# A change to a kernel

A Trainium2 kernel in raw Bass. Each change is traced through the code before it is run; then its result is given, and at the end why.

## The inputs

The reference program's inputs, by name, type and shape:

~~~text
x: float32 [32, 128, 128]
cond_1024: float32 [32, 128]
fside_Bx1x1024x16_0: float32 [32, 1, 128, 16]
itok_B_14_1018: int32 [32]
L0_cond_W_f: float32 [128, 128]
L0_cond_b_f: float32 [128]
L0_cond_W_i: float32 [128, 128]
L0_cond_b_i: float32 [128]
L0_cond_W_h: float32 [128, 128]
L0_cond_b_h: float32 [128]
L1_cond_W_router: float32 [8, 256]
L1_cond_router_bias: float32 [8]
L1_cond_s_w1: float32 [2, 256, 128]
L1_cond_s_w3: float32 [2, 256, 128]
L1_cond_s_w2: float32 [2, 128, 256]
L1_cond_r_w1: float32 [8, 128, 128]
L1_cond_r_w2: float32 [8, 128, 128]
L2_cond_W: float32 [128, 128]
L2_cond_fc_bias: float32 [128]
~~~

## The kernel

This version passes the check below. Parts that the changes do not touch are left out, as marked.

~~~python
import concourse.bass as bass
from concourse import mybir
from contextlib import ExitStack
B, S, D = 32, 128, 128
R = 16
E = 8
SHARED = 2
GB = 4
N = GB * S
GROUPS = B // GB
PAD = S + 1
EPS = 1e-8
KEEP = 0.8
BIG = 3.0e38
SU = SHARED * 2
NH = 6
HALF = N // 2
KEPT = 128
MIDDLE = (2, 3, 4, 5)
NM = len(MIDDLE)
APART = 4
WF, WI, WH = 0, 1, 2
W1, W3, WR = 0, SU, 2 * SU
UPS = 2 * SU + E
X_CHUNKS = ((0, 1), (1, 2), (2, 3), (3, GROUPS))
TILE = 32
COND, BIASES, ROUTER = 0, B, B + 4
ROUTE_BIAS = ROUTER + 2 * TILE
INDEX = ROUTE_BIAS + E
RANK = INDEX + 2
SMALL = RANK + E
GATE_STEPS = 23
SETUP_STEPS = 8
def build(nc, xT, small_in, vT, uD, itok, gatesT, s1T, s3T, s2T, r1T, r2T, wlT, outT):
    F32, F32R, I32 = mybir.dt.float32, mybir.dt.float32r, mybir.dt.int32
    ALU, ACT, AX = mybir.AluOpType, mybir.ActivationFunctionType, mybir.AxisListType
    gate_dram = nc.dram_tensor("gate_dram", [GROUPS, TILE, N], F32, kind="Internal").ap()
    with ExitStack() as ctx:
        def sb(name, shape, dt=F32):
            return ctx.enter_context(nc.sbuf_tensor(name, shape, dt))
        def sem(name):
            return ctx.enter_context(nc.semaphore(name))
        w_gate = sb("w_gate", [128, 3, 128])
        w_raw = sb("w_raw", [128, UPS, 128])
        w_hi = sb("w_hi", [128, UPS, 128], F32R)
        w_lo = sb("w_lo", [128, UPS, 128], F32R)
        w_down = sb("w_down", [128, SU + E, 128])
        w_gate_hi = sb("w_gate_hi", [128, 3, 128], F32R)
        w_gate_lo = sb("w_gate_lo", [128, 3, 128], F32R)
        x_hi = sb("x_hi", [128, N], F32R)
        x_lo = sb("x_lo", [128, N], F32R)
        down_hi = sb("down_hi", [128, NM, 128], F32R)
        down_lo = sb("down_lo", [128, NM, 128], F32R)
        w_lin = sb("w_lin", [128, 2 * S])
        small = sb("small", [128, SMALL])
        router = small[:, ROUTER:ROUTER + 2 * TILE].rearrange("p (h e) -> p h e", h=2)
        cond = small[:, COND:COND + B]
        biases = small[:, BIASES:BIASES + 4]
        route_bias = small[:, ROUTE_BIAS:ROUTE_BIAS + E]
        rank = small[:, RANK:RANK + E]
        index = small[:, INDEX:INDEX + 2]
        eps_col = sb("eps_col", [128, 1])
        ones = sb("ones", [128, 128])
        scan_mask = sb("scan_mask", [128, GB * PAD])
        tok_i = sb("tok_i", [128, B], I32)
        tok_f = sb("tok_f", [128, B])
        keep = sb("keep", [128, B])
        all_zero = sb("all_zero", [128, B])
        hit_a = sb("hit_a", [128, B])
        hit_b = sb("hit_b", [128, B])
        gain = sb("gain", [128, B])
        bias2 = sb("bias2", [128, B])
        route_cond = sb("route_cond", [128, GROUPS])
# ... lines 74 to 108 left out
        silu = [sb(f"silu{p}", [128, N]) for p in range(2)]
        h_shared = sb("h_shared", [128, SU, N])
        h_gated = [sb(f"h_gated{p}", [128, N]) for p in range(NH)]
        gated_hi = [sb(f"gated_hi{p}", [128, N], F32R) for p in range(NM)]
# ... lines 113 to 120 left out
        two_banks = ctx.enter_context(nc.psum_tensor("two_banks", [128, 2, N], F32))
        bank = [two_banks[:, 0, :]] + [ctx.enter_context(nc.psum_tensor(f"bank{i}", [128, N], F32)) for i in range(1, 7)]
        ACC, ROUTE, LINEAR = bank[5], bank[6], two_banks[:, 1, :]
        ROWS, PAIR = 2 * R, 2 * S
        PAIRS = ((bank[1], bank[2]), (bank[3], bank[4]), (bank[0], bank[1]), (bank[2], bank[3]))
        GATE_BANKS = (bank[4], bank[0], bank[1])
        FIRST_GATES = ((bank[4], bank[0], bank[3]), (bank[1], bank[2], ACC))
        SECOND_GATES = (bank[0], LINEAR, ACC)
        def gate_banks(g):
            return SECOND_GATES if g == 1 else GATE_BANKS
        UP = (bank[2], bank[3], bank[4], bank[0], bank[1], bank[2], bank[3], bank[4])
        LAST = (LINEAR, bank[6], bank[0], bank[1])
# ... lines 133 to 142 left out
        pool_ready, pads_ready, padding_ready = sem("pool_ready"), sem("pads_ready"), sem("padding_ready")
        keep_ready = sem("keep_ready")
        setup_step, cond_routed, route_cond_ready = sem("setup_step"), sem("cond_routed"), sem("route_cond_ready")
        shared_split, routed_split = sem("shared_split"), sem("routed_split")
        gate_weight_split, x_hi_ready, x_lo_ready = sem("gate_weight_split"), sem("x_hi_ready"), sem("x_lo_ready")
        gates_mm = sem("gates_mm")
# ... lines 149 to 174 left out
        def side(h):
            return slice(h * HALF, (h + 1) * HALF)
        def padded(h):
            return slice(h * 2 * PAD, (h + 1) * 2 * PAD)
        def pair_of(t, h):
            return t[:].rearrange("p (b s) -> p b s", b=GB)[:, 2 * h:2 * h + 2]
        def part(h, first, second):
            return (first, second)[h]
        def cols(g):
            return slice(g * N, (g + 1) * N)
        def seq(t):
            return t[:].rearrange("p (b s) -> p b s", b=GB)
        def backwards(t):
            return t[:, ::-1]
        @block.sync
        def _(sp):
            def load_x(c):
                a, b = X_CHUNKS[c]
                sp.dma_start(x_all[:, a * N:b * N], xT[:, a * N:b * N]).then_inc(x_loaded[c], 16)
            def load_lowrank(g):
                if g >= 2:
                    sp.wait_ge(lowrank_mm, 2 * g - 2)
                sp.dma_start(v_in[g % 2][:], vT[:, g * D:(g + 1) * D]).then_inc(v_loaded[g % 2], 16)
                sp.dma_start(u_in[g % 2][:], uD[:, cols(g)]).then_inc(u_loaded[g % 2], 16)
# ... lines 199 to 208 left out
            def store(g):
                sp.wait_ge(out_ready, g + 1)
                sp.dma_start(outT[:, cols(g)], out_sb[:]).then_inc(out_stored, 16)
# ... lines 212 to 214 left out
            sp.dma_start(w_lin[:], wlT).then_inc(consts_loaded, 16)
            sp.dma_start(w_raw[:, W1:W3, :], s1T).then_inc(s1_loaded, 16)
            sp.dma_start(w_raw[:, W3:WR, :], s3T).then_inc(s3_loaded, 16)
            sp.dma_start(w_raw[:, WR:UPS, :], r1T).then_inc(r1_loaded, 16)
            sp.dma_start(w_down[:, 0:SU], s2T).then_inc(down_loaded, 16)
            sp.dma_start(w_down[:, SU:], r2T).then_inc(down_loaded, 16)
            load_x(2)
            load_lowrank(1)
# ... lines 223 to 238 left out
        def _(act):
            def load_table(name):
                nc.scalar.preload_act_table_set(name)
            def first_sigmoids(h):
                act.wait_ge(part(h, half_gates, gates_mm), 1)
                nc.scalar.activation(forget[0][:, side(h)], FIRST_GATES[h][0][:, 0:HALF], ACT.Sigmoid, bias=biases[:, 0:1])\
                    .then_inc(part(h, half_forget, forget_ready), 1)
                act.wait_ge(part(h, half_gates, gates_mm), 2)
                nc.scalar.activation(inp[:, side(h)], FIRST_GATES[h][1][:, 0:HALF], ACT.Sigmoid, bias=biases[:, 1:2])\
                    .then_inc(part(h, half_inp, inp_ready), 1)
            def sigmoids(g):
                act.wait_ge(gates_mm, 3 * g + 1)
                if g >= 2:
                    act.wait_ge(forget_norm_ready, g - 1)
                nc.scalar.activation(forget[g % 2][:], gate_banks(g)[0][:], ACT.Sigmoid, bias=biases[:, 0:1])\
                    .then_inc(forget_ready, 1)
                act.wait_ge(gates_mm, 3 * g + 2)
                act.wait_ge(inp_cand_ready, g)
                nc.scalar.activation(inp[:], gate_banks(g)[1][:], ACT.Sigmoid, bias=biases[:, 1:2]).then_inc(inp_ready, 1)
            def first_logs(h):
                act.wait_ge(part(h, half_sum, gate_sum_ready), 1)
                nc.scalar.activation(log_sum[:, side(h)], gate_sum[:, side(h)], ACT.Ln, bias=eps_col[:, 0:1])\
                    .then_inc(part(h, half_log, log_sum_ready), 1)
            def first_inverses(h):
                act.wait_ge(part(h, half_log, log_sum_ready), 1)
                nc.scalar.activation(inv_sum[:, side(h)], log_sum[:, side(h)], ACT.Exp, scale=-1.0)\
                    .then_inc(part(h, half_inv, inv_sum_ready), 1)
            def inverses(g):
                act.wait_ge(gate_sum_ready, g + 1)
                nc.scalar.activation(log_sum[:], gate_sum[:], ACT.Ln, bias=eps_col[:, 0:1]).then_inc(log_sum_ready, 1)
                act.wait_ge(log_sum_ready, g + 1)
                if g >= 1:
                    act.wait_ge(new_info_ready, g)
                nc.scalar.activation(inv_sum[:], log_sum[:], ACT.Exp, scale=-1.0).then_inc(inv_sum_ready, 1)
            def first_retentions(h):
                act.wait_ge(part(h, half_norm, forget_norm_ready), 1)
                nc.scalar.activation(pair_of(log_ret, h)[:, :, 1:PAD], pair_of(forget_norm, h), ACT.Ln, bias=eps_col[:, 0:1])\
                    .then_inc(part(h, half_ret, log_ret_ready), 1)
            def first_scalings(h):
                act.wait_ge(part(h, half_cum, log_cum_ready), 1)
                for j in range(2 * h, 2 * h + 2):
                    last = nc.scalar.activation(scaling[:, j * S:(j + 1) * S], log_cum[:, j * PAD:j * PAD + S], ACT.Exp,
                                                scale=-1.0, bias=log_cum[:, j * PAD + S:(j + 1) * PAD])
                last.then_inc(part(h, half_scaling, scaling_ready), 1)
                nc.scalar.activation(pair_of(retained, h), pair_of(log_cum, h)[:, :, 1:PAD], ACT.Exp)\
                    .then_inc(part(h, half_retained, retained_ready), 1)
            def scores(g):
                act.wait_ge(route_mm, g + 1)
                if g == 0:
                    act.wait_ge(route_cond_ready, 1)
                else:
                    act.wait_ge(score_ready, g)
                nc.scalar.activation(score_rows[:], ROUTE[:, 0:S], ACT.Sigmoid, bias=route_cond[:, g:g + 1])\
                    .then_inc(score_rows_ready, 1)
            def split_x1(g):
                act.wait_ge(x1_ready, g + 1)
                nc.scalar.activation(x1_hi[g % 2][:], x1[g % 2][:], ACT.Copy).then_inc(x1_hi_ready, 1)
            def silus(g):
                for s in range(SU):
                    k = SU * g + s
                    act.wait_ge(shared_mm, k + 1)
                    if k >= 2:
                        act.wait_ge(h_shared_ready, k - 1)
                    nc.scalar.activation(silu[s % 2][:], PAIRS[s][0][:], ACT.Silu).then_inc(silu_ready, 1)
                    if s == 1 and g >= 2:
                        output(g - 2)
                    if s == 1 and g == 0:
                        split_x1(0)
                    if s == 2 and g == 0:
                        act.wait_ge(r1_loaded, 16)
                        nc.scalar.activation(w_hi[:, WR:UPS, :], w_raw[:, WR:UPS, :], ACT.Copy).then_inc(routed_split, 1)
            def gelu(g, e):
                act.wait_ge(expert_mm, E * g + e + 1)
                nc.scalar.activation(UP[e][:], UP[e][:], ACT.Gelu).then_inc(gelu_ready, 1)
            def x_high(g):
                act.wait_ge(x_loaded[len(X_CHUNKS) - 1], 16)
                if g > APART:
                    act.wait_ge(gates_mm, 3 * g)
                nc.scalar.activation(x_hi[:], x_all[:, cols(g)], ACT.Copy).then_inc(x_hi_ready, 1)
            def gated_high(g, i):
                k = E * g + MIDDLE[i]
                act.wait_ge(h_gated_ready, k + 1)
                if g >= 2:
                    act.wait_ge(down_mm, k - E + 1)
                nc.scalar.activation(gated_hi[i][:], h_gated[k % NH][:], ACT.Copy).then_inc(gated_hi_ready, 1)
            def linear(g):
                act.wait_ge(linear_mm, g + 1)
                if g == 0:
                    act.wait_ge(setup_step, SETUP_STEPS)
                for j in range(GB):
                    last = nc.scalar.activation(LINEAR[:, j * S:(j + 1) * S], LINEAR[:, j * S:(j + 1) * S], ACT.Gelu,
                                                bias=bias2[:, GB * g + j:GB * g + j + 1])
                last.then_inc(act2_ready, 1)
            def output(g):
                act.wait_ge(x3_ready, g + 1)
                if g >= 1:
                    act.wait_ge(out_stored, 16 * g)
                for j in range(GB):
                    last = nc.scalar.activation(out_sb[:, j * S:(j + 1) * S], x3[:, j * S:(j + 1) * S], ACT.Copy,
                                                scale=gain[:, GB * g + j:GB * g + j + 1])
                last.then_inc(out_ready, 1)
            load_table("sigmoid_and_others")
            act.dma_start(w_gate[:], gatesT).then_inc(wg_loaded, 16)
            act.dma_start(small[:], small_in).then_inc(small_loaded, 16)
            act.dma_start(tok_i[:], itok.partition_broadcast(128)).then_inc(tok_loaded, 16)
            act.wait_ge(small_loaded, 16)
            act.wait_ge(pads_ready, 4)
            first_sigmoids(0)
            first_sigmoids(1)
            load_table("natural_log_exp_and_others")
            first_logs(0)
            first_logs(1)
            first_inverses(0)
            first_inverses(1)
            first_retentions(0)
            first_retentions(1)
            first_scalings(0)
            first_scalings(1)
            load_table("sigmoid_and_others")
            sigmoids(1)
            scores(0)
            for g in range(GROUPS):
                nxt = g + 1 < GROUPS
                if g >= 1 and nxt:
                    load_table("natural_log_exp_and_others")
                    inverses(g + 1)
                load_table("silu_and_others")
                silus(g)
                if g == 0:
                    load_table("natural_log_exp_and_others")
                    inverses(1)
                if g + 2 < GROUPS:
                    load_table("sigmoid_and_others")
                    sigmoids(g + 2)
                load_table("gelu_and_others")
                if APART <= g + 3 < GROUPS:
                    x_high(g + 3)
                for e in range(E):
                    gelu(g, e)
                    if e == 1 and g >= 1:
                        linear(g - 1)
                    if e - 1 in MIDDLE and g >= 1:
                        gated_high(g, MIDDLE.index(e - 1))
                    if e == 5 and g == 0:
                        act.wait_ge(down_loaded, 32)
                        nc.scalar.activation(down_hi[:], w_down[:, SU + MIDDLE[0]:SU + MIDDLE[0] + NM], ACT.Copy)\
                            .then_inc(down_split, 1)
                    if e == 2 and g == 1:
                        nc.scalar.activation(w_gate_hi[:], w_gate[:], ACT.Copy).then_inc(gate_weight_split, 1)
                    if e == 2 and g >= 1 and nxt:
                        split_x1(g + 1)
                    if e == 4 and g == 0:
                        act.wait_ge(s1_loaded, 16)
                        act.wait_ge(s3_loaded, 16)
                        nc.scalar.activation(w_hi[:, W1:WR, :], w_raw[:, W1:WR, :], ACT.Copy).then_inc(shared_split, 1)
                if g == 0:
                    split_x1(1)
                if nxt:
                    load_table("sigmoid_and_others")
                    scores(g + 1)
            output(GROUPS - 2)
            for j in range(GB):
                act.wait_ge(last_linear_mm, j + 1)
                column = GB * (GROUPS - 1) + j
                nc.scalar.activation(LAST[j][:, 0:S], LAST[j][:, 0:S], ACT.Gelu, bias=bias2[:, column:column + 1])\
                    .then_inc(last_act2_ready, 1)
        @block.gpsimd
        def _(pool):
            nc.gpsimd.memset(ones[:], 1.0).then_inc(pool_ready, 1)
            nc.gpsimd.memset(gate_cols[:], 0.0).then_inc(padding_ready, 1)
            def new_infos(g):
                pool.wait_ge(inv_sum_ready, g + 1)
                pool.wait_ge(inp_cand_ready, g + 1)
                if g == 1:
                    pool.wait_ge(suffix_ready, 1)
                else:
                    pool.wait_ge(gate_step, GATE_STEPS * (g - 1) + 9)
                nc.gpsimd.tensor_tensor(new_info[:], inp_cand[:], inv_sum[:], ALU.mult).then_inc(new_info_ready, 1)
            def scale(g):
                pool.wait_ge(suffix_ready, g)
                pool.wait_ge(new_info_ready, g + 1)
                pool.wait_ge(scaled_cum_ready, g)
                nc.gpsimd.tensor_tensor(seq(scaled)[:, :, 1:PAD], seq(suffix)[:, :, 1:PAD], seq(new_info), ALU.mult)\
                    .then_inc(scaled_ready, 1)
            def add_x(g):
                pool.wait_ge(decay_ready, g)
                if g >= 2:
                    pool.wait_ge(x1_ready, g)
                    pool.wait_ge(scaled_cum_ready, g + 1)
                nc.gpsimd.tensor_tensor(seq(x_decay), seq(decay)[:, :, 1:PAD], seq(x_all[:, cols(g)]), ALU.add)\
                    .then_inc(x_decay_ready, 1)
            def split_x1(g):
                pool.wait_ge(x1_hi_ready, g + 1)
                nc.gpsimd.tensor_tensor(x1_lo[g % 2][:], x1[g % 2][:], x1_hi[g % 2][:].bitcast(F32), ALU.subtract)\
                    .then_inc(x1_lo_ready, 1)
            def gate_total(g):
                pool.wait_ge(forget_ready, g + 1)
                pool.wait_ge(inp_ready, g + 1)
                pool.wait_ge(log_sum_ready, g)
                nc.gpsimd.tensor_tensor(gate_sum[:], forget[g % 2][:], inp[:], ALU.add).then_inc(gate_sum_ready, 1)
            def first_low(g):
                k = E * g + MIDDLE[0]
                pool.wait_ge(gated_hi_ready, NM * (g - 1) + 1)
                if g >= 2:
                    pool.wait_ge(down_mm, k - E + 1)
                nc.gpsimd.tensor_tensor(gated_lo[0][:], h_gated[k % NH][:], gated_hi[0][:].bitcast(F32), ALU.subtract)\
                    .then_inc(first_lo_ready, 1)
            pool.wait_ge(x1_ready, 1)
# ... lines 447 to 458 left out
        def _(dve):
            tt = nc.vector.tensor_tensor
            def normalize(g):
                dve.wait_ge(inv_sum_ready, g + 1)
                tt(forget_norm[:], forget[g % 2][:], inv_sum[:], ALU.mult).then_inc(forget_norm_ready, 1)
                dve.wait_ge(forget_norm_ready, g + 1)
                nc.vector.tensor_scalar(seq(rate)[:, :, 1:PAD], seq(forget_norm), EPS, None, ALU.add).then_inc(rate_ready, 1)
            def suffix_product(g):
                dve.wait_ge(rate_ready, g)
                dve.wait_ge(scaled_ready, g)
                nc.vector.tensor_tensor_scan(backwards(suffix), backwards(rate), backwards(pad_one), 1.0, ALU.mult, ALU.add)\
                    .then_inc(suffix_ready, 1)
            def decay_product(g):
                nc.vector.tensor_copy(seq(carry)[:, :, 0:1], cond[:, GB * g:GB * (g + 1)].unsqueeze(2)).then_inc(carry_ready, 1)
                dve.wait_ge(carry_ready, g)
                dve.wait_ge(x_decay_ready, g - 1)
                nc.vector.tensor_tensor_scan(decay[:], rate[:], carry[:], 0.0, ALU.mult, ALU.add).then_inc(decay_ready, 1)
            def first_total(h):
                dve.wait_ge(part(h, half_forget, forget_ready), 1)
                dve.wait_ge(part(h, half_inp, inp_ready), 1)
                tt(gate_sum[:, side(h)], forget[0][:, side(h)], inp[:, side(h)], ALU.add)\
                    .then_inc(part(h, half_sum, gate_sum_ready), 1)
            def first_candidates(h):
                dve.wait_ge(part(h, half_gates, gates_mm), 3)
                nc.vector.scalar_tensor_tensor(inp_cand[:, side(h)], FIRST_GATES[h][2][:, 0:HALF], biases[:, 2:3],
                                               inp[:, side(h)], ALU.add, ALU.mult)\
                    .then_inc(part(h, half_cand, inp_cand_ready), 1)
            def first_normalize(h):
                dve.wait_ge(part(h, half_inv, inv_sum_ready), 1)
                tt(forget_norm[:, side(h)], forget[0][:, side(h)], inv_sum[:, side(h)], ALU.mult)\
                    .then_inc(part(h, half_norm, forget_norm_ready), 1)
            def first_news(h):
                dve.wait_ge(part(h, half_cand, inp_cand_ready), 1)
                tt(new_info[:, side(h)], inp_cand[:, side(h)], inv_sum[:, side(h)], ALU.mult)\
                    .then_inc(part(h, half_new, new_info_ready), 1)
            def first_retention(h):
                dve.wait_ge(part(h, half_ret, log_ret_ready), 1)
                nc.vector.tensor_tensor_scan(log_cum[:, padded(h)], scan_mask[:, padded(h)], log_ret[:, padded(h)], 0.0,
                                             ALU.mult, ALU.add).then_inc(part(h, half_cum, log_cum_ready), 1)
            def first_scale(h):
                dve.wait_ge(part(h, half_scaling, scaling_ready), 1)
                dve.wait_ge(part(h, half_new, new_info_ready), 1)
                tt(pair_of(scaled, h)[:, :, 1:PAD], pair_of(scaling, h), pair_of(new_info, h), ALU.mult)\
                    .then_inc(part(h, half_scaled, scaled_ready), 1)
            def first_scaled_sum(h):
                dve.wait_ge(part(h, half_scaled, scaled_ready), 1)
                nc.vector.tensor_tensor_scan(scaled_cum[:, padded(h)], scan_mask[:, padded(h)], scaled[:, padded(h)], 0.0,
                                             ALU.mult, ALU.add).then_inc(part(h, half_scaled_cum, scaled_cum_ready), 1)
            def first_hidden_state(h):
                dve.wait_ge(part(h, half_scaled_cum, scaled_cum_ready), 1)
                dve.wait_ge(part(h, half_retained, retained_ready), 1)
                for j in range(2 * h, 2 * h + 2):
                    last = nc.vector.scalar_tensor_tensor(
                        hidden[:, j * S:(j + 1) * S], retained[:, j * S:(j + 1) * S], cond[:, j:j + 1],
                        scaled_cum[:, j * PAD + 1:(j + 1) * PAD], ALU.mult, ALU.add)
                last.then_inc(part(h, half_hidden, hidden_ready), 1)
            def first_residual1(h):
                dve.wait_ge(part(h, half_hidden, hidden_ready), 1)
                tt(x1[0][:, side(h)], hidden[:, side(h)], x_all[:, side(h)], ALU.add).then_inc(part(h, half_x1, x1_ready), 1)
            def scaled_sum(g):
                dve.wait_ge(scaled_ready, g + 1)
                nc.vector.tensor_tensor_scan(scaled_cum[:], scan_mask[:], scaled[:], 0.0, ALU.mult, ALU.add)\
                    .then_inc(scaled_cum_ready, 1)
            def residual1(g):
                dve.wait_ge(scaled_cum_ready, g + 1)
                dve.wait_ge(x_decay_ready, g)
                tt(seq(x1[g % 2]), seq(scaled_cum)[:, :, 1:PAD], seq(x_decay), ALU.add).then_inc(x1_ready, 1)
            def candidates(g):
                dve.wait_ge(gates_mm, 3 * g + 3)
                dve.wait_ge(inp_ready, g + 1)
                dve.wait_ge(new_info_ready, g)
                nc.vector.scalar_tensor_tensor(inp_cand[:], gate_banks(g)[2][:], biases[:, 2:3], inp[:], ALU.add, ALU.mult)\
                    .then_inc(inp_cand_ready, 1)
            def turn_scores(g):
                dve.wait_ge(score_rows_ready, g + 1)
                if g >= 1:
                    dve.wait_ge(gates_T_ready, g)
                nc.vector.transpose(score[:], score_rows[:]).then_inc(score_ready, 1)
            sc = score[:].rearrange("p (k c) -> p k c", c=TILE)[:, :, 0:E]
            gate_out = gate_cols[:].rearrange("p (k c) -> p k c", c=TILE)[:, :, 0:E]
            def wide(t):
                return t[:].unsqueeze(2).to_broadcast([128, GB, E])
            def per_expert(t):
                return t.unsqueeze(1).to_broadcast([128, GB, E])
            def gate_link(g, done):
                def link(ins, wait=True):
                    nonlocal done
                    ins.then_inc(gate_step, 1)
                    done += 1
                    if wait:
                        dve.wait_ge(gate_step, GATE_STEPS * g + done)
                return link
            def mark_top(link, a, src):
                link(nc.vector.tensor_reduce(t1["max" + a][:], t8[src][:], AX.X, ALU.max))
                link(tt(t8["top" + a][:], t8[src][:], wide(t1["max" + a]), ALU.is_equal))
            def mark_first(link, a):
                link(tt(t8["ranked" + a][:], t8["top" + a][:], per_expert(rank), ALU.mult))
                link(nc.vector.tensor_reduce(t1["first" + a][:], t8["ranked" + a][:], AX.X, ALU.max))
                link(tt(t8["one" + a][:], t8["ranked" + a][:], wide(t1["first" + a]), ALU.is_equal))
            def top_first(g):
                link = gate_link(g, 0)
                dve.wait_ge(score_ready, g + 1)
                link(tt(t8["biased"][:], sc, per_expert(route_bias), ALU.add))
                mark_top(link, "1", "biased")
            def one_first(g):
                mark_first(gate_link(g, 3), "1")
            def top_second(g):
                link = gate_link(g, 6)
                link(nc.vector.scalar_tensor_tensor(t8["rest"][:], t8["one1"][:], -BIG, t8["biased"][:],
                                                    ALU.mult, ALU.add))
                mark_top(link, "2", "rest")
            def one_second(g):
                mark_first(gate_link(g, 9), "2")
            def chosen_sum(g):
                link = gate_link(g, 12)
                link(tt(t8["chosen"][:], t8["one1"][:], t8["one2"][:], ALU.add))
                link(tt(t8["kept"][:], t8["chosen"][:], sc, ALU.mult))
                link(nc.vector.tensor_reduce(t1["denom"][:], t8["kept"][:], AX.X, ALU.add))
            def chosen_inverse(g):
                link = gate_link(g, 15)
                link(nc.vector.tensor_scalar(t1["denom_eps"][:], t1["denom"][:], 1e-9, None, ALU.add), wait=False)
                link(nc.vector.tensor_scalar(t1["valid"][:], t1["denom"][:], 1e-9, None, ALU.is_gt))
                link(nc.vector.reciprocal(t1["inv_denom"][:], t1["denom_eps"][:]), wait=False)
                link(nc.vector.tensor_scalar(t1["fallback"][:], t1["valid"][:], -0.5, 0.5, ALU.mult, ALU.add))
            def chosen_gates(g):
                link = gate_link(g, 19)
                if g == 0:
                    dve.wait_ge(padding_ready, 1)
                link(tt(t1["gain_valid"][:], t1["inv_denom"][:], t1["valid"][:], ALU.mult), wait=False)
                link(tt(t8["even"][:], t8["chosen"][:], wide(t1["fallback"]), ALU.mult))
                link(tt(t8["gate_a"][:], t8["kept"][:], wide(t1["gain_valid"]), ALU.mult))
                link(tt(gate_out, t8["gate_a"][:], t8["even"][:], ALU.add), wait=False)
            def gates_out(g):
                dve.wait_ge(gate_step, GATE_STEPS * (g + 1))
                if g >= 1:
                    dve.wait_ge(gate_stored, 16 * g)
                nc.vector.transpose(gate_T[:], gate_cols[:]).then_inc(gates_T_ready, 1)
            def shared(g, s):
                k = SU * g + s
                dve.wait_ge(silu_ready, k + 1)
                nc.vector.scalar_tensor_tensor(h_shared[:, s, :], silu[s % 2][:], 1.0 / SHARED, PAIRS[s][1][:],
                                               ALU.mult, ALU.mult).then_inc(h_shared_ready, 1)
            def expert(g, e):
                k = E * g + e
                dve.wait_ge(gelu_ready, k + 1)
                if e % 2 == 0:
                    dve.wait_ge(gates_loaded[g % 2][e // 2], 16 * (g // 2 + 1))
                if k >= NH:
                    dve.wait_ge(down_mm, k - NH + 1)
                tt(h_gated[k % NH][:], UP[e][:], gates[g % 2][:, e * N:(e + 1) * N], ALU.mult).then_inc(h_gated_ready, 1)
            def x_low(g):
                if g == APART:
                    dve.wait_ge(gate_weight_split, 1)
                    tt(w_gate_lo[:], w_gate[:], w_gate_hi[:].bitcast(F32), ALU.subtract).then_inc(gate_weight_split, 1)
                dve.wait_ge(x_hi_ready, g - APART + 1)
                if g > APART:
                    dve.wait_ge(gates_mm, 3 * g)
                tt(x_lo[:], x_all[:, cols(g)], x_hi[:].bitcast(F32), ALU.subtract).then_inc(x_lo_ready, 1)
            def gated_low(g, i):
                k = E * g + MIDDLE[i]
                dve.wait_ge(gated_hi_ready, NM * (g - 1) + i + 1)
                if g >= 2:
                    dve.wait_ge(down_mm, k - E + 1)
                tt(gated_lo[i][:], h_gated[k % NH][:], gated_hi[i][:].bitcast(F32), ALU.subtract).then_inc(gated_lo_ready, 1)
            def residual2(g):
                dve.wait_ge(down_mm, E * (g + 1))
                if g >= 1:
                    dve.wait_ge(linear_mm, g)
                nc.vector.scalar_tensor_tensor(x2[:], ACC[:], 1.0 / 4, x1[g % 2][:], ALU.mult, ALU.add)\
                    .then_inc(x2_ready, 1)
            def effective(g):
                dve.wait_ge(lowrank_mm, 2 * g + 2)
                if g == 0:
                    dve.wait_ge(consts_loaded, 16)
                if g >= 2:
                    dve.wait_ge(linear_mm, g - 1)
                nc.vector.scalar_tensor_tensor(w_eff[g % 2][:].rearrange("p (h c) -> p h c", h=2), two_banks[:, :, 0:PAIR],
                                               1.0 / (D * R), w_lin[:].unsqueeze(1).to_broadcast([128, 2, PAIR]),
                                               ALU.mult, ALU.add).then_inc(w_eff_ready, 1)
            def residual3(g):
                dve.wait_ge(act2_ready, g + 1)
                dve.wait_ge(x2_ready, g + 1)
                if g >= 1:
                    dve.wait_ge(out_ready, g)
                tt(x3[:], LINEAR[:], x2[:], ALU.add).then_inc(x3_ready, 1)
            setup = [0]
            def link(ins):
                setup[0] += 1
                ins.then_inc(setup_step, 1)
                dve.wait_ge(setup_step, setup[0])
            nc.vector.memset(eps_col[:], EPS).then_inc(pads_ready, 1)
            nc.vector.memset(seq(log_ret)[:, :, 0:1], 0.0).then_inc(pads_ready, 1)
            nc.vector.memset(seq(scaled)[:, :, 0:1], 0.0).then_inc(pads_ready, 1)
            link(nc.vector.memset(scan_mask[:], 1.0))
            nc.vector.memset(seq(scan_mask)[:, :, 0:1], 0.0).then_inc(pads_ready, 1)
            nc.vector.memset(seq(rate)[:, :, 0:1], 0.0).then_inc(pads_ready, 1)
            nc.vector.memset(carry[:], 0.0).then_inc(pads_ready, 1)
            nc.vector.memset(pad_one[:], 0.0).then_inc(pads_ready, 1)
            dve.wait_ge(pads_ready, 7)
            nc.vector.memset(seq(pad_one)[:, :, 0:1], 1.0).then_inc(pads_ready, 1)
            dve.wait_ge(pads_ready, 8)
            dve.wait_ge(small_loaded, 16)
            nc.vector.tensor_scalar(keep[:], cond, KEEP, None, ALU.is_lt).then_inc(keep_ready, 1)
            link(nc.vector.tensor_scalar(bias2[:], cond, biases[:, 3:4], None, ALU.add))
            dve.wait_ge(tok_loaded, 16)
            link(nc.vector.tensor_copy(tok_f[:], tok_i[:]))
            nc.vector.tensor_scalar(hit_a[:], tok_f[:], index[:, 0:1], None, ALU.is_equal)
            link(nc.vector.tensor_scalar(hit_b[:], tok_f[:], index[:, 1:2], None, ALU.is_equal))
            link(tt(hit_a[:], hit_a[:], hit_b[:], ALU.add))
            first_total(0)
            first_total(1)
            first_candidates(0)
            first_candidates(1)
            dve.wait_ge(cond_routed, 1)
            link(nc.vector.tensor_scalar(all_zero[:], ROUTE[:, KEPT:KEPT + B], 0.0, None, ALU.is_equal))
            nc.vector.tensor_copy(route_cond[:], ROUTE[:, KEPT + B:KEPT + B + GROUPS]).then_inc(route_cond_ready, 1)
            effective(0)
            first_normalize(0)
            first_normalize(1)
            first_news(0)
            first_retention(0)
            first_news(1)
            first_retention(1)
            first_scale(0)
            first_scaled_sum(0)
            first_scale(1)
            first_hidden_state(0)
            first_residual1(0)
            first_scaled_sum(1)
            first_hidden_state(1)
            first_residual1(1)
            candidates(1)
            def first_x1_low():
                dve.wait_ge(x1_hi_ready, 1)
                tt(x1_lo[0][:], x1[0][:], x1_hi[0][:].bitcast(F32), ALU.subtract).then_inc(x1_lo_ready, 1)
            def shared_low():
                dve.wait_ge(shared_split, 1)
                tt(w_lo[:, W1:WR, :], w_raw[:, W1:WR, :], w_hi[:, W1:WR, :].bitcast(F32), ALU.subtract)\
                    .then_inc(shared_split, 1)
            def routed_low():
                dve.wait_ge(routed_split, 1)
                tt(w_lo[:, WR:UPS, :], w_raw[:, WR:UPS, :], w_hi[:, WR:UPS, :].bitcast(F32), ALU.subtract)\
                    .then_inc(routed_split, 1)
            def down_low():
                dve.wait_ge(down_split, 1)
                tt(down_lo[:], w_down[:, SU + MIDDLE[0]:SU + MIDDLE[0] + NM], down_hi[:].bitcast(F32), ALU.subtract)\
                    .then_inc(down_split, 1)
            def mask_gain():
                link(tt(hit_b[:], all_zero[:], hit_a[:], ALU.mult))
                link(tt(gain[:], hit_b[:], keep[:], ALU.max))
                nc.vector.tensor_scalar(gain[:], gain[:], 1.0, None, ALU.add).then_inc(keep_ready, 1)
                dve.wait_ge(keep_ready, 2)
                assert setup[0] == SETUP_STEPS, setup
            def first_step():
                turn_scores(0)
                top_first(0)
                one_first(0)
                top_second(0)
                shared(0, 0)
                one_second(0)
                shared(0, 1)
                chosen_sum(0)
                chosen_inverse(0)
                chosen_gates(0)
                shared(0, 2)
                gates_out(0)
                first_x1_low()
                shared(0, 3)
                routed_low()
                normalize(1)
                suffix_product(1)
                candidates(2)
                expert(0, 0)
                expert(0, 1)
                decay_product(1)
                expert(0, 2)
                expert(0, 3)
                scaled_sum(1)
                expert(0, 4)
                residual1(1)
                expert(0, 5)
                expert(0, 6)
                expert(0, 7)
                shared_low()
            def start(g):
                nxt = g + 1 < GROUPS
                if APART <= g + 2 < GROUPS:
                    x_low(g + 2)
                turn_scores(g)
                top_first(g)
                one_first(g)
                effective(g)
                top_second(g)
                residual2(g - 1)
                shared(g, 0)
                one_second(g)
                chosen_sum(g)
                shared(g, 1)
                chosen_inverse(g)
                chosen_gates(g)
                gates_out(g)
                if nxt:
                    normalize(g + 1)
                shared(g, 2)
                if nxt:
                    suffix_product(g + 1)
                shared(g, 3)
                if g == 1:
                    down_low()
                    mask_gain()
            def experts(g):
                nxt = g + 1 < GROUPS
                if g + 2 < GROUPS:
                    candidates(g + 2)
                if nxt:
                    decay_product(g + 1)
                    scaled_sum(g + 1)
                expert(g, 0)
                expert(g, 1)
                if nxt:
                    residual1(g + 1)
                expert(g, 2)
                expert(g, 3)
                residual3(g - 1)
                expert(g, 4)
                expert(g, 5)
                gated_low(g, 1)
                expert(g, 6)
                gated_low(g, 2)
                gated_low(g, 3)
                expert(g, 7)
            first_step()
            for g in range(1, GROUPS):
                start(g)
                experts(g)
            last = GROUPS - 1
            dve.wait_ge(down_mm, E * GROUPS)
            dve.wait_ge(linear_mm, last)
            for h in range(2):
                half = slice(h * HALF, (h + 1) * HALF)
                nc.vector.scalar_tensor_tensor(x2[:, half], ACC[:, half], 1.0 / 4, x1[last % 2][:, half], ALU.mult, ALU.add)\
                    .then_inc(last_x2_ready, 1)
            for j in range(GB):
                dve.wait_ge(last_x2_ready, j // 2 + 1)
                nc.vector.tensor_scalar(x2_gain[:, j * S:(j + 1) * S], x2[:, j * S:(j + 1) * S],
                                        gain[:, GB * last + j:GB * last + j + 1], None, ALU.mult).then_inc(x2_gain_ready, 1)
            dve.wait_ge(out_ready, last)
            for j in range(GB):
                dve.wait_ge(last_act2_ready, j + 1)
                dve.wait_ge(x2_gain_ready, j + 1)
                done = nc.vector.scalar_tensor_tensor(x3[:, j * S:(j + 1) * S], LAST[j][:, 0:S],
                                                      gain[:, GB * last + j:GB * last + j + 1],
                                                      x2_gain[:, j * S:(j + 1) * S], ALU.mult, ALU.add)
                if j % 2:
                    done.then_inc(last_out_ready, 1)
        @block.tensor
        def _(pe):
            def split_product(out, w, g):
                hi, lo = x1_hi[g % 2][:], x1_lo[g % 2][:]
                nc.tensor.matmul(out, w_hi[:, w, :], hi, start=True, stop=False)
                nc.tensor.matmul(out, w_lo[:, w, :], hi, start=False, stop=False)
                return nc.tensor.matmul(out, w_hi[:, w, :], lo, start=False, stop=True)
            def keep_clock(n):
                for _ in range(n):
                    nc.tensor.matmul(ROUTE[:, 0:128], ones[:], ones[:], start=True, stop=True)
            def gate_waits(g, n):
                if g == 1:
                    pe.wait_ge((w_eff_ready, w_eff_ready, inp_cand_ready)[n], 1)
                elif g >= 2 and n == 0:
                    pe.wait_ge(h_shared_ready, SU * (g - 2) + 2)
                elif g >= 2 and n == 1:
                    pe.wait_ge(silu_ready, SU * (g - 2) + 3)
                elif g >= 2:
                    pe.wait_ge(h_shared_ready, SU * (g - 2) + 3)
            def first_gates(h, n):
                nc.tensor.matmul(FIRST_GATES[h][n][:, 0:HALF], w_gate[:, n, :], x_all[:, side(h)], start=True, stop=True)\
                    .then_inc(part(h, half_gates, gates_mm), 1)
            def gates_pre(g):
# ... lines 837 to 839 left out
                for n in (WF, WI, WH):
                    gate_waits(g, n)
                    if g < APART:
                        last = nc.tensor.matmul(gate_banks(g)[n][:], w_gate[:, n, :], x_all[:, cols(g)], start=True, stop=True)
                    else:
                        if n == WF:
                            pe.wait_ge(gate_weight_split, 2)
                            pe.wait_ge(x_lo_ready, g - APART + 1)
                        nc.tensor.matmul(gate_banks(g)[n][:], w_gate_hi[:, n, :], x_hi[:], start=True, stop=False)
                        nc.tensor.matmul(gate_banks(g)[n][:], w_gate_lo[:, n, :], x_hi[:], start=False, stop=False)
                        last = nc.tensor.matmul(gate_banks(g)[n][:], w_gate_hi[:, n, :], x_lo[:], start=False, stop=True)
                    last.then_inc(gates_mm, 1)
            def lowrank(g):
                pe.wait_ge(v_loaded[g % 2], 16 * (g // 2 + 1))
                pe.wait_ge(u_loaded[g % 2], 16 * (g // 2 + 1))
                if g == 0:
                    pe.wait_ge(half_inp, 1)
                else:
                    pe.wait_ge(h_gated_ready, E * (g - 1) + 4)
                if g >= 2:
                    pe.wait_ge(x3_ready, g - 1)
                for h in range(2):
                    rows = slice(h * ROWS, (h + 1) * ROWS)
                    nc.tensor.matmul(two_banks[:, h, 0:PAIR], v_in[g % 2][rows, :], u_in[g % 2][rows, h * PAIR:(h + 1) * PAIR],
                                     start=True, stop=True, tile_position=(h * ROWS, 0)).then_inc(lowrank_mm, 1)
            def whole_product(out, w, columns):
                return nc.tensor.matmul(out, w_raw[:, w, :], x1[0][:, columns], start=True, stop=True)
            def first_shared_half(h, s):
                if s == 0:
                    pe.wait_ge(part(h, half_x1, x1_ready), 1)
                if h == 0 and s == 0:
                    pe.wait_ge(s1_loaded, 16)
                    pe.wait_ge(s3_loaded, 16)
                    pe.wait_ge(forget_ready, 1)
                    pe.wait_ge(inp_ready, 1)
                if h == 0 and s == 1:
                    pe.wait_ge(half_cand, 1)
                    pe.wait_ge(half_forget, 1)
                whole_product(PAIRS[s][0][:, side(h)], W1 + s, side(h))
                last = whole_product(PAIRS[s][1][:, side(h)], W3 + s, side(h))
                if h == 1:
                    last.then_inc(shared_mm, 1)
            def first_shared(s):
                pe.wait_ge(*((forget_ready, 2) if s == 2 else (h_shared_ready, 1)))
                whole_product(PAIRS[s][0][:], W1 + s, slice(0, N))
                pe.wait_ge(silu_ready, s - 1)
                whole_product(PAIRS[s][1][:], W3 + s, slice(0, N)).then_inc(shared_mm, 1)
            def shared_up(g, s):
                if g == 1 and s == 0:
                    pe.wait_ge(shared_split, 2)
                if s == 0:
                    pe.wait_ge(x1_lo_ready, g + 1)
                if s == 0:
                    pe.wait_ge(h_gated_ready, E * (g - 1) + 5)
                elif s == 1:
                    pe.wait_ge(h_gated_ready, E * (g - 1) + 7)
                elif s == 2:
                    pe.wait_ge(w_eff_ready, g + 1)
                else:
                    pe.wait_ge(h_shared_ready, SU * g + 1)
                split_product(PAIRS[s][0][:], W1 + s, g)
                if s == 0:
                    pe.wait_ge(h_gated_ready, E * (g - 1) + 6)
                elif s == 1:
                    pe.wait_ge(h_gated_ready, E * (g - 1) + 8)
                elif s == 2:
                    pe.wait_ge(silu_ready, SU * g + 1)
                else:
                    pe.wait_ge(silu_ready, SU * g + 2)
                split_product(PAIRS[s][1][:], W3 + s, g).then_inc(shared_mm, 1)
            def shared_down(g, s):
                if g == 0 and s == 0:
                    pe.wait_ge(down_loaded, 32)
                    pe.wait_ge(inp_cand_ready, 2)
                if g >= 1 and s == 0:
                    pe.wait_ge(x2_ready, g)
                pe.wait_ge(h_shared_ready, SU * g + s + 1)
                nc.tensor.matmul(ACC[:], w_down[:, s, :], h_shared[:, s, :], start=(s == 0), stop=False)
            def route(g):
                pe.wait_ge(x1_ready, g + 1)
                if g >= 1:
                    pe.wait_ge(score_rows_ready, g)
                for j in range(GB):
                    last = nc.tensor.matmul(ROUTE[j * TILE:(j + 1) * TILE, 0:S], router[:, 0, :], x1[g % 2][:, j * S:(j + 1) * S],
                                            start=True, stop=True, tile_position=(0, j * TILE))
                last.then_inc(route_mm, 1)
            def up(g, e):
                if g == 0 and e == 0:
                    pe.wait_ge(routed_split, 2)
                    pe.wait_ge(x1_lo_ready, 1)
                last_group = g + 2 >= GROUPS
                if e == 0:
                    pe.wait_ge(silu_ready, SU * g + 4)
                elif e == 1:
                    pe.wait_ge(h_shared_ready, SU * g + 4)
                elif e == 2:
                    pe.wait_ge(*((h_shared_ready, SU * g + 2) if last_group else (forget_ready, g + 3)))
                elif e == 3:
                    pe.wait_ge(*((silu_ready, SU * g + 3) if last_group else (inp_ready, g + 3)))
                elif e == 4:
                    pe.wait_ge(*((h_shared_ready, SU * g + 3) if last_group else (inp_cand_ready, g + 3)))
                else:
                    pe.wait_ge(h_gated_ready, E * g + e - 4)
                split_product(UP[e][:], WR + e, g).then_inc(expert_mm, 1)
            def expert_down(g, e):
                k = E * g + e
                if g >= 1 and e in MIDDLE:
                    i = MIDDLE.index(e)
                    pe.wait_ge(down_split, 2)
# ... lines 949 to 958 left out
                pe.wait_ge(h_gated_ready, k + 1)
                nc.tensor.matmul(ACC[:], w_down[:, SU + e, :], h_gated[k % NH][:], start=False, stop=(e == E - 1))\
                    .then_inc(down_mm, 1)
            def linear(g):
                pe.wait_ge(x2_ready, g + 1)
                pe.wait_ge(w_eff_ready, g + 1)
                if g >= 1:
                    pe.wait_ge(x3_ready, g)
                for j in range(GB):
                    last = nc.tensor.matmul(LINEAR[:, j * S:(j + 1) * S], w_eff[g % 2][:, j * S:(j + 1) * S],
                                            x2[:, j * S:(j + 1) * S], start=True, stop=True)
                last.then_inc(linear_mm, 1)
            def step(g):
# ... lines 972 to 988 left out
                for e in range(E):
                    if e == 5 and g == 0:
                        route(1)
                    if e == 6 and g == 0:
                        lowrank(1)
                        shared_up(1, 0)
                    if e == 2 and g >= 1:
                        up(g, 7)
                        if nxt:
# ... lines 998 to 1012 left out
            first_gates(1, WH)
            pe.wait_ge(keep_ready, 1)
            nc.tensor.matmul(ROUTE[:, KEPT:KEPT + B], ones[:], keep[:], start=True, stop=True)
            for j in range(GB):
# ... lines 1017 to 1042 left out
_OUT = (D, B * S)
def kernel(x, cond_1024, fside_Bx1x1024x16_0, itok_B_14_1018, L0_cond_W_f, L0_cond_b_f, L0_cond_W_i, L0_cond_b_i,
# ... lines 1045 to 1049 left out
    def lay(a, *axes):
        a = np.asarray(a)
        return np.ascontiguousarray(a.transpose(*axes) if axes else a)
# ... lines 1053 to 1062 left out
    arrays = {
# ... lines 1064 to 1074 left out
        "gatesT": lay(np.stack([np.asarray(a) for a in (L0_cond_W_f, L0_cond_W_i, L0_cond_W_h)]), 2, 0, 1),
        "s1T": lay(s_w1.reshape(SU, 128, D), 2, 0, 1),
        "s3T": lay(s_w3.reshape(SU, 128, D), 2, 0, 1),
        "s2T": lay(s_w2.reshape(SHARED, D, 2, 128), 3, 0, 2, 1).reshape(128, SU, D),
        "r1T": lay(L1_cond_r_w1, 2, 0, 1),
        "r2T": lay(L1_cond_r_w2, 2, 0, 1),
# ... lines 1081 to 1083 left out
    args = [nc.dram_tensor(f"in_{n}", a.shape, mybir.dt.from_np(a.dtype), kind="ExternalInput").ap()
            for n, a in arrays.items()]
    out = nc.dram_tensor("out_T", _OUT, mybir.dt.float32, kind="ExternalOutput").ap()
# ... lines 1087 to 1091 left out
~~~

## The check

Each version is built for the chip and then run in the instruction-level simulator with its race detector on. The run must end, and the outputs must be finite and agree with the reference within bounds. A version can fail by a data race, a semaphore race, a deadlock, NaN or inf, wrong values, a read of memory that it has not written, or a refusal by the build. The simulator fills memory that was never written with NaN and refuses most reads of bytes that still belong to an earlier tile.

## Change 1, to the kernel above

~~~diff
--- before.py
+++ after.py
@@ -18,7 +18,7 @@
 KEPT = 128
 MIDDLE = (2, 3, 4, 5)
 NM = len(MIDDLE)
-APART = 4
+APART = 3
 WF, WI, WH = 0, 1, 2
 W1, W3, WR = 0, SU, 2 * SU
 UPS = 2 * SU + E
@@ -383,7 +383,7 @@
                         act.wait_ge(down_loaded, 32)
                         nc.scalar.activation(down_hi[:], w_down[:, SU + MIDDLE[0]:SU + MIDDLE[0] + NM], ACT.Copy)\
                             .then_inc(down_split, 1)
-                    if e == 2 and g == 1:
+                    if e == 7 and g == 0:
                         nc.scalar.activation(w_gate_hi[:], w_gate[:], ACT.Copy).then_inc(gate_weight_split, 1)
                     if e == 2 and g >= 1 and nxt:
                         split_x1(g + 1)
@@ -691,10 +691,11 @@
             def first_x1_low():
                 dve.wait_ge(x1_hi_ready, 1)
                 tt(x1_lo[0][:], x1[0][:], x1_hi[0][:].bitcast(F32), ALU.subtract).then_inc(x1_lo_ready, 1)
-            def shared_low():
+            def shared_low(first, past):
                 dve.wait_ge(shared_split, 1)
-                tt(w_lo[:, W1:WR, :], w_raw[:, W1:WR, :], w_hi[:, W1:WR, :].bitcast(F32), ALU.subtract)\
-                    .then_inc(shared_split, 1)
+                pairs = [t[:, W1:WR, :].rearrange("p (h s) c -> p h s c", h=2)[:, :, first:past, :]
+                         for t in (w_lo, w_raw, w_hi)]
+                tt(pairs[0], pairs[1], pairs[2].bitcast(F32), ALU.subtract).then_inc(shared_split, 1)
             def routed_low():
                 dve.wait_ge(routed_split, 1)
                 tt(w_lo[:, WR:UPS, :], w_raw[:, WR:UPS, :], w_hi[:, WR:UPS, :].bitcast(F32), ALU.subtract)\
@@ -739,10 +740,11 @@
                 expert(0, 5)
                 expert(0, 6)
                 expert(0, 7)
-                shared_low()
+                shared_low(0, 1)
+                shared_low(1, SU)
             def start(g):
                 nxt = g + 1 < GROUPS
-                if APART <= g + 2 < GROUPS:
+                if APART < g + 2 < GROUPS:
                     x_low(g + 2)
                 turn_scores(g)
                 top_first(g)
@@ -757,15 +759,14 @@
                 chosen_inverse(g)
                 chosen_gates(g)
                 gates_out(g)
+                if g + 2 == APART:
+                    x_low(APART)
                 if nxt:
                     normalize(g + 1)
                 shared(g, 2)
                 if nxt:
                     suffix_product(g + 1)
                 shared(g, 3)
-                if g == 1:
-                    down_low()
-                    mask_gain()
             def experts(g):
                 nxt = g + 1 < GROUPS
                 if g + 2 < GROUPS:
@@ -779,6 +780,8 @@
                     residual1(g + 1)
                 expert(g, 2)
                 expert(g, 3)
+                if g == 1:
+                    down_low()
                 residual3(g - 1)
                 expert(g, 4)
                 expert(g, 5)
@@ -787,6 +790,8 @@
                 gated_low(g, 2)
                 gated_low(g, 3)
                 expert(g, 7)
+                if g == 1:
+                    mask_gain()
             first_step()
             for g in range(1, GROUPS):
                 start(g)
@@ -885,8 +890,8 @@
                 pe.wait_ge(silu_ready, s - 1)
                 whole_product(PAIRS[s][1][:], W3 + s, slice(0, N)).then_inc(shared_mm, 1)
             def shared_up(g, s):
-                if g == 1 and s == 0:
-                    pe.wait_ge(shared_split, 2)
+                if g == 1 and s < 2:
+                    pe.wait_ge(shared_split, 2 + s)
                 if s == 0:
                     pe.wait_ge(x1_lo_ready, g + 1)
                 if s == 0:
~~~

### Trace

1. The hunks in order.
 - `APART = 4` becomes 3. It touches the ScalarE guard `APART <= g + 3 < GROUPS`, `if g > APART` in `x_high`/`x_low`, the wait indices `g - APART + 1`, and the PE branch `if g < APART` in `gates_pre`.
 - `w_gate_hi` is written at e == 7, g == 0 instead of e == 2, g == 1; semaphore `gate_weight_split`.
 - `shared_low(first, past)` subtracts a slice of `w_lo[:, W1:WR, :]` viewed as (h=2, s=4); semaphore `shared_split`.
 - It is called twice, (0,1) and (1,4), so `shared_split` ends at 3.
 - `start`: `x_low(g + 2)` at the head now needs `APART < g + 2`; `x_low(APART)` moves behind `gates_out` when g + 2 == APART, that is g = 1.
 - `down_low` and `mask_gain` leave `start(1)` for `experts(1)`: after `expert(1,3)` and after `expert(1,7)`.
 - `shared_up(1, s)` waits `shared_split` at 2 for s=0 and 3 for s=1.

2. Counts of x splits. GROUPS = 32/4 = 8. ScalarE `x_high(g + 3)` runs while 3 <= g+3 < 8: g = 0..4 gives groups 3,4,5,6,7, five increments. DVE: `x_low(3)` in start(1), then `start(g)` with 3 < g+2 < 8 gives g = 2..5, groups 4,5,6,7. The same five, in order. `x_hi_ready` targets g-2 = 1..5 match. PE `gates_pre(g)` for g >= 3 waits `x_lo_ready` g-2 = 1..5, which also match.

3. Is x_hi overwritten while read? `x_high(3)` skips the guard (g > APART false) and is the first write. `x_high(4)` waits `gates_mm` 12. In `gates_mm`, group 0's second half contributes 3 and each later group 3, so 12 means groups 0..3 are done; the last increment sits on the matmul reading `x_lo`, and matmuls finish in program order. The wait closes the PE read. Does DVE's `x_low(3)` finish reading `x_hi` before `x_high(4)`? Group 3's gates wait `x_lo_ready` 1 first, so `gates_mm` 12 implies it. `x_low(4)` also waits 12 before writing x_lo. Closed transitively.

4. Data for x_high(3): it waits `x_loaded[len(X_CHUNKS) - 1]`, the chunk (3, 8), columns 3N to 8N. Group 3 lies in it. `x_low(3)` reads x_all after `x_hi_ready` 1, which followed that load. `x_high(3)` runs in g=0 ahead of the gelus, so it depends only on the DMA; the chunk 3 issue is in left-out SP lines and not shown, but earlier at least it was needed at g=1. If the SP queue issues it late behind a wait on gate work of group 0, ScalarE would stall before gelu(0,0). Lines 223 to 238 are omitted; nothing there is assumed.

5. The weight split. ScalarE writes `w_gate_hi` at (0, 7), `gate_weight_split` = 1, reading w_gate. Does ScalarE itself know w_gate loaded? `wg_loaded` is incremented by the DMA; PE's first gates need it, and `gelu(0,7)` follows a wait on `expert_mm`, whose matmuls follow `first_gates` on PE and therefore its wait. The wait itself is in left-out lines, but x_all and w_gate are read there in the passing code. ScalarE also waits `half_gates` 1, incremented by a matmul reading w_gate. Closed.
 DVE in `x_low`: `if g == APART` waits 1, writes w_gate_lo, reaches 2. `x_low(APART)` is called once, at g = 1. PE waits 2 on `n == WF` of every split group; first is group 3. `w_gate_lo` has no earlier reader. Closed.

6. Deadlock around x_low(3) in start(1). DVE there waits `gate_weight_split` 1 and `x_hi_ready` 1. ScalarE reaches both in g=0: `x_high(3)` before the gelus, the weight copy after `gelu(0,7)`. Gelu(0,7) needs `expert_mm` 8, that is up(0,7), which waits `h_gated_ready` at 3, given by expert(0,2) in `first_step`. DVE has passed all of first_step by then. After (0,7) ScalarE performs `split_x1(1)`, needing x1_ready 2 from residual1(1), also first_step. No cycle.
 When do gates 3 issue? Sigmoids(3) occur on ScalarE at g=1 after silus(1), waiting `gates_mm` 10. Silus(1) need shared_up(1,·); those depend on shared(1,·) on DVE. DVE order in start(1): shared(1,0), shared(1,1), gates_out, x_low(3), normalize(2), shared(1,2), shared(1,3). `gate_waits(3, WF)` needs `h_shared_ready` 4*1+2 = 6, that is shared(1,1), which precedes x_low(3). `gate_waits(3, WI)` needs `silu_ready` 7. PE position of gates_pre(3) relative to shared_up(1,2..3) is in left-out `step`, but x_low(3)'s own waits need nothing from PE beyond step 5. WH needs `h_shared_ready` 7, shared(1,2), after normalize(2), which needs inverses(2), run before silus(1). Closed.

7. `normalize(2)` writes forget_norm and is unaffected by the new neighbour; x_low(3) writes only w_gate_lo and x_lo. The DVE pair in x_low: the second subtract does not read w_gate_lo. Fine. The two-source inputs start at partition 0, so no quadrant issue.

8. shared_low slices. `w_hi[:, 0:8, :]` as "p (h s) c" with h=2 gives s=4: h=0 is W1..W3, h=1 is W3..WR. `first:past` = 0:1 covers w indices 0 and 4; 1:4 covers 1,2,3 and 5,6,7. Union is all eight. Shapes [128,2,1,128] and [128,2,3,128], 4-D with partition; do these fit the instruction? The Trainium skill's scalar-operand page says `s3s3d3_tt` has three 3-D patterns. Here partition plus (h, s, c): steps 512, 128, 1; s and c are contiguous and within three free dims in any case. Slicing [:, :, first:past, :] keeps a legal AP. `bitcast(F32)` on a 4-byte F32R view changes no size. Outputs are F32R, as before.

9. Semaphore `shared_split`: ScalarE 1, then DVE 2, then 3. Both calls wait 1. The second increment can only be DVE's because each DVE call follows wait 1; the DVE queue is strict FIFO and the two writes come back to back. Does `wait 2` mean the first piece landed? The increments come from one in-order engine, so the first completes first. PE wait 2 for s=0 reads w indices 0 and 4: the first piece. Wait 3 for s=1 covers 1 and 5; s=2,3 follow on PE in order. Later groups follow too. Closed.
 Is the (0,1) piece enough for `shared_up(1, 0)`? `split_product` reads w_lo at W1+0 = 0 and W3+0 = 4. Yes.

10. Does shared_up(1,0) in step(0) at e==6 wait on something DVE reaches only later? `shared_low` was already at the end of first_step; expert(0,7) precedes it, needing gelu(0,7), up(0,7). Up(0,7)'s position on PE is the left-out part, but the old wait already sat behind expert(0,7), so the first piece comes no later than before in that order. s=1 waits 3, one instruction on.

11. down_low moved. It waits `down_split` 1 (ScalarE at (0,5)) and raises it to 2. PE's expert_down(1, e in MIDDLE) waits 2; first at e=2. DVE is now at expert(1,0..3) before down_low. Does any expert(1,e) need PE to pass expert_down(1,2)? `expert(1,e)`: k = 8+e, waits `down_mm` k-5: for e=3, down_mm 6, i.e. expert_down(0,5). Group 0 downs do not take the MIDDLE branch. So down_low is reached. Could PE stall at expert_down(1,2) before up(1,3) is issued? `up(1,e)` for e=3 is needed by gelu(1,3), needed by expert(1,3). The fragment `if e == 2 and g >= 1: up(g, 7)` places up(g,7) in the down loop at e=2, so up(1,0..6) precede or interleave before; up(1,7) waits h_gated 8+3 = 11, expert(1,2). So ups 0..6 are in the queue ahead of down 2, and experts 0..3 need only them. Residual1(2) between needs x_decay and scaled sums on DVE/Pool, and `decay_product`, none from down 2. Candidates(3) needs gates_mm 12: gates_pre(3) must be ahead on PE; that demand is unchanged.
 gated_high(1,0) on ScalarE at e=3 needs h_gated 11; it does not touch down_lo. Closed.

12. mask_gain moved to after expert(1,7). Consumers: ScalarE `linear(0)` waits `setup_step` SETUP_STEPS = 8 when g == 0. That `linear(0)` is called in ScalarE's g=1 loop: after gelu(1,1) (`e == 1 and g >= 1`). Count `link` calls: scan_mask 1, bias2 2, tok_f 3, hit_b 4, hit_a 5, all_zero 6, then mask_gain's two, 7 and 8. So ScalarE blocks after gelu(1,1) until mask_gain has run. mask_gain is behind DVE's expert(1,2), which waits `gelu_ready` k+1 = 11, gelu(1,2). ScalarE issues gelu(1,2) only after linear(0). DVE also stops at residual3(0), needing `act2_ready` 1 from linear(0). The cycle: linear(0) waits setup_step 8; setup_step 8 waits expert(1,2); expert(1,2) waits gelu(1,2), behind linear(0) on the in-order ScalarE queue. Every link is in printed lines.

13. Can anything else raise `setup_step` to 8? Only DVE's `link` with `setup[0]` does, and the gate chain uses its own `gate_link` on `gate_step`. Printed code has exactly six links before mask_gain, and the assert `setup[0] == SETUP_STEPS` holds with mask_gain's two. So the value stays at 6. The diff leaves linear's wait unchanged.

14. Weighing. Hunks on APART, w_gate, shared_low and down_low close. The moved `mask_gain` leaves ScalarE and VectorE waiting on each other in group 1 on every schedule, before any output. The forecast is a hang at ScalarE's `act.wait_ge(setup_step, SETUP_STEPS)` in linear(0), with VectorE held at expert(1,2).

Verdict before the run: it deadlocks (chance of passing: 3 in 100).

### Result

The version deadlocked.

~~~text
DeadlockException: Deadlock detected!
simulate(): machine quiescent with 25 timeline(s) still parked — deadlock:
  core 0 I-1194: parked on SemWait { wait: SyncWait { sync_type: semaphore, id: 171, ant_name: Some("gelu_ready"), wait_mode: sem_ge_imm, wait_value: Some(11), wait_reg: None }, receive_overhead_ns: 11 }
  core 0 I-2248: parked on SemWait { wait: SyncWait { sync_type: semaphore, id: 172, ant_name: Some("h_gated_ready"), wait_mode: sem_ge_imm, wait_value: Some(11), wait_reg: None }, receive_overhead_ns: 29 }
  core 0 I-306: parked on SemWait { wait: SyncWait { sync_type: semaphore, id: 130, ant_name: Some("setup_step"), wait_mode: sem_ge_imm, wait_value: Some(8), wait_reg: None }, receive_overhead_ns: 8 }
[cut]
~~~

## Trying a fix

Step 12 found this cycle. I-306 is ScalarE in linear(0) at setup_step 8, I-1194 is VectorE in expert(1, 2) at gelu_ready 11, and I-2248 at h_gated_ready 11 fits up(1, 7). The message is cut. mask_gain must precede expert(1, 2); after expert(1, 1) the move survives.

~~~diff
--- before.py
+++ after.py
@@ -777,4 +777,6 @@
                 expert(g, 0)
                 expert(g, 1)
+                if g == 1:
+                    mask_gain()
                 if nxt:
                     residual1(g + 1)
@@ -791,6 +793,4 @@
                 gated_low(g, 3)
                 expert(g, 7)
-                if g == 1:
-                    mask_gain()
             first_step()
             for g in range(1, GROUPS):
~~~

expert(1, 1) needs only gelu(1, 1), which ScalarE issues before linear(0); the two links then bring setup_step to 8, and the count asserted is unchanged. gain is also finished before residual3(0), hence before output(0). VectorE provably reached expert(1, 2) in the failing run, so nothing earlier blocks. The remaining risk is what the hang hid: down_low behind expert(1, 3), the left-out PE order, and the values of group 3 with split gates. Chance of passing: 88 in 100.

The patched version passed the check.

The run confirms that the patched version completes with correct values; it was not run on a chip. It cures the cycle but gives up part of the move: `mask_gain` now precedes `expert(1, 2)`. "mask_gain must precede expert(1, 2)" holds only while `linear(0)` waits for `SETUP_STEPS`: it reads `bias2`, the second link. "needs only gelu(1, 1)" is false: `expert(1, 1)` also waits `down_mm` 4. The other hunks were not run alone.

## Why change 1 failed

A wait on an in-order queue deadlocks when the increments it needs lie behind work that this queue issues only after the wait. In the passing kernel `mask_gain()` stood in `start(1)`, before any expert of group 1.

The rule comes from the code and the Trainium skill's PSUM page: ScalarE and VectorE queues are strict FIFO. A chip would therefore hang too (not run).

The trace in hindsight. Step 12 decided it, with the six-link count that step 13 rechecks.

Step 12 also says "DVE also stops at residual3(0)": false, since `expert(1, 2)` comes before `expert(1, 3)`, `down_low` and `residual3(0)`, so VectorE never gets there. Step 11 says "So down_low is reached": false in the failing version for the same reason. Its "experts 0..3 need only them" is false too: `expert(1, 2)` and `expert(1, 3)` also need `linear(0)`, which stands before `gelu(1, 2)` on ScalarE.

Step 11's placing of `up(1, 0)` to `up(1, 6)` ahead of down 2 rested on the left-out part of `step`. Steps 4, 6 and 10 also left load or TensorE order open. The failing run already shows that `x_high(3)`, `x_low(3)` and the `shared_up` calls of group 1 did not block, since VectorE had come as far as `expert(1, 2)`. The patched version completes with these hunks in place, `down_low` behind `expert(1, 3)` included.

To carry over. When a call that increments a counter moves later on one in-order queue, look up every wait that needs those increments and check whether the new place depends on work behind that wait.
